# Compressed interaction network over embedded features, followed by a top MLP

A Trainium2 kernel in raw Bass, and a series of changes to it. Each change is traced through the code, then its result is given.

The kernel gathers 39 embeddings per sample with gpsimd and works through 4 chunks of 4 steps, each step covering 32 samples as 512 columns. In each step the vector engine multiplies replicated rows into z_whole or z_full, and the tensor engine contracts the products with turned weights into acc0 and acc1. The split units go through a head made by scalar and a tail made by vector, so that three float32r matmuls replace one. Scalar also drains PSUM into x1, x2 and the per-sample products g_sum, from which the third layer and then the top layers are computed. Semaphore counts, formed by Step.count and Step.place, order the engines, and sync moves x0 and x1 through DRAM to replicate them.

## The inputs

The reference program's inputs, by name, type and shape:

~~~text
dense_ctx: float32 [512, 16]
ids: int32 [512, 39]
tbl_0: float32 [12500, 16]
tbl_1: float32 [1250, 16]
tbl_2: float32 [1250, 16]
tbl_3: float32 [1250, 16]
tbl_4: float32 [1250, 16]
tbl_5: float32 [1250, 16]
tbl_6: float32 [125000, 16]
tbl_7: float32 [1000, 16]
tbl_8: float32 [1250, 16]
tbl_9: float32 [12500, 16]
tbl_10: float32 [1250, 16]
tbl_11: float32 [125000, 16]
tbl_12: float32 [1000, 16]
tbl_13: float32 [125000, 16]
tbl_14: float32 [1000, 16]
tbl_15: float32 [12500, 16]
tbl_16: float32 [12500, 16]
tbl_17: float32 [125000, 16]
tbl_18: float32 [1000, 16]
tbl_19: float32 [125000, 16]
tbl_20: float32 [1250, 16]
tbl_21: float32 [1250, 16]
tbl_22: float32 [1000, 16]
tbl_23: float32 [1000, 16]
tbl_24: float32 [125000, 16]
tbl_25: float32 [12500, 16]
tbl_26: float32 [125000, 16]
tbl_27: float32 [12500, 16]
tbl_28: float32 [1250, 16]
tbl_29: float32 [125000, 16]
tbl_30: float32 [1250, 16]
tbl_31: float32 [12500, 16]
tbl_32: float32 [125000, 16]
tbl_33: float32 [1250, 16]
tbl_34: float32 [125000, 16]
tbl_35: float32 [125000, 16]
tbl_36: float32 [1250, 16]
tbl_37: float32 [1000, 16]
tbl_38: float32 [125000, 16]
W_top1: float32 [400, 512]
b_top1: float32 [512]
W_top2: float32 [512, 256]
b_top2: float32 [256]
W_top3: float32 [256, 1]
L0_rec_W0: float32 [128, 1521]
L0_rec_b0: float32 [128]
L0_rec_W1: float32 [128, 4992]
L0_rec_b1: float32 [128]
L0_rec_W2: float32 [128, 4992]
L0_rec_b2: float32 [128]
~~~

## The kernel

This version passes the check below.

~~~python
from contextlib import ExitStack
import concourse.bass as bass
from concourse import mybir
F32 = mybir.dt.float32
F32R = mybir.dt.float32r
I32 = mybir.dt.int32
U32 = mybir.dt.uint32
ALU = mybir.AluOpType
ACT = mybir.ActivationFunctionType
AX = mybir.AxisListType
P = 128
B, NF, D, H = 512, 39, 16, 128
CH = B // P
SPC = 4
STEPS = CH * SPC
N = B * D // STEPS
BS = N // D
JL, KL = 8, 16
NJ = 5
ND = (NF + 1) // 2
DPT = P // NF
NT0 = -(-ND // DPT)
NK1 = H // KL
ROWS_X0 = NF + ND - 1
JLAST = NF - (NJ - 1) * JL
GB = P // D
GRP = N // P
NG = NF + 1
L0_UNITS = [(t, min(2, NT0 - t)) for t in range(0, NT0, 2)]
def l0_rows(t):
    return NF * min(DPT, ND - DPT * t)
A_UNITS = [(J, K) for K in (0, 2) for J in range(NJ)]
B_UNITS = [(J, K) for K in (4, 6) for J in range(NJ)]
UNITS = ([("A", u) for u in A_UNITS] + [("B", u) for u in B_UNITS])
L0_FIRST = 7
for n_, u_ in enumerate(L0_UNITS):
    UNITS.insert(L0_FIRST + 2 * n_, ("L0", u_))
NU = len(UNITS)
L0_ALL = [i for i, (kind, _) in enumerate(UNITS) if kind == "L0"]
L0_LAST = L0_ALL[-1]
A_LAST = max(i for i, (kind, _) in enumerate(UNITS) if kind == "A")
B_FIRST = min(i for i, (kind, _) in enumerate(UNITS) if kind == "B")
SPLIT_MORE = [i for i in range(0, NU, 2) if i not in L0_ALL] + [21]
SPLIT_LESS = [i for i in SPLIT_MORE if i not in (16, 21)]
def is_split(i, q):
    return i in (SPLIT_MORE if q % SPC < 2 else SPLIT_LESS)
def units_before(q, split):
    return sum(is_split(i, step) == split for step in range(q) for i in range(NU))
SPLIT_PER_CHUNK = units_before(SPC, True)
WHOLE_PER_CHUNK = units_before(SPC, False)
RING_W = 4
RING_F = 2
RING_S = 3
assert SPLIT_PER_CHUNK % RING_S == 0 and SPLIT_PER_CHUNK % RING_F == 0 and WHOLE_PER_CHUNK % RING_W == 0
class Step:
    def __init__(self, c, q, has_next=True):
        self.c, self.q, self.has_next = c, q, has_next
        self.static = isinstance(c, int)
    def count(self, per_step, const):
        return self.c * (SPC * per_step) + (per_step * self.q + const)
    def units(self):
        if self.q == -1:
            return L0_ALL
        rest = [i for i in range(NU) if i not in L0_ALL]
        if not self.has_next:
            return rest
        if self.static and self.c * SPC + self.q == 0:
            return L0_ALL + rest
        return list(range(NU))
    def place(self, i, split, through=0):
        order = self.units()
        upto = order if i is None else order[:order.index(i) + through]
        before = sum(is_split(u, self.q) == split for u in upto)
        if self.q == -1:
            return before, before
        per = SPLIT_PER_CHUNK if split else WHOLE_PER_CHUNK
        const = before + units_before(self.q, split) + sum(is_split(u, -1) == split for u in L0_ALL)
        return self.c * per + const, const
    def done(self, i, split):
        return self.place(i, split, 1)[0]
def wait(eng, sem, value):
    if isinstance(value, int) and value <= 0:
        return
    eng.wait_ge(sem, value)
def build(nc, dense_ctx, ids, tables, w_top1, b_top1, w_top2, b_top2, w_top3, w0, b0, w1, b1, w2, b2,
          ident_in, mask_in, out):
    ctx = ExitStack()
    with ctx:
        def sb(name, shape, dt=F32):
            return ctx.enter_context(nc.sbuf_tensor(name, shape, dt))
        def ps(name):
            return ctx.enter_context(nc.psum_tensor(name, [P, 512], F32))
        def sem(name):
            return ctx.enter_context(nc.semaphore(name))
        x0_dram = nc.dram_tensor("x0_scratch", [ROWS_X0, B * D], F32).ap()
        x1_dram = nc.dram_tensor("x1_scratch", [STEPS, H, N], F32).ap()
        l1_split, l1_whole = ([(u[0], u[1] + m) for i, (kind, u) in enumerate(UNITS) if kind != "L0"
                               and split in (is_split(i, 0), is_split(i, 2)) for m in range(2)]
                              for split in (True, False))
        l1_split.sort(key=lambda t: t[0] == NJ - 1)
        l1_whole.sort(key=lambda t: t[0] == NJ - 1)
        w1_head = sb("w1_head", [P, len(l1_split), H], F32R)
        w1_tail = sb("w1_tail", [P, len(l1_split), H], F32R)
        w1_whole = sb("w1_whole", [P, len(l1_whole), H])
        w0_tiles = sb("w0_tiles", [P, NT0, H])
        w2_tiles = sb("w2_tiles", [P, NF, H])
        ident = sb("ident", [P, P])
        mask = sb("mask", [P, GB])
        bias = sb("bias", [P, 3])
        bias16 = sb("bias16", [P, 1])
        bias_top = sb("bias_top", [P, 6])
        wt3 = sb("wt3", [P, 2])
        g_sum = sb("g_sum", [P, NG, P])
        raw = g_sum[:, 0:NF, :].rearrange("p a b -> p (a b)")
        rep_j = sb("rep_j", [P, 2, NJ, N])
        rep_l0 = sb("rep_l0", [P, 1 + NT0, N])
        rep_x1 = sb("rep_x1", [P, NK1, N])
        z_whole = sb("z_whole", [P, RING_W, 2, N])
        z_bytes = z_whole[:].rearrange("p r t n -> p (r t n)")
        w0_raw = z_bytes[:, 0:NF * NF]
        w0_sym = z_bytes[:, 2048:2048 + ND * NF].rearrange("p (d j) -> p d j", d=ND)
        z_full = sb("z_full", [P, RING_F, 2, N])
        z_head = sb("z_head", [P, RING_S, 2, N], F32R)
        z_tail = sb("z_tail", [P, RING_S, 2, N], F32R)
        idx = sb("idx", [P, NF], I32)
        emb = sb("emb", [P, NF, D])
        x0_sb = sb("x0_sb", [P, P * D])
        x0_p = sb("x0_p", [P, CH * GRP, NF])
        x0_blk = sb("x0_blk", [P, GRP, NG, GB])
        x1_sb = sb("x1_sb", [P, N])
        x2_sb = sb("x2_sb", [P, N])
        x2_p = sb("x2_p", [P, GRP, H])
        z0 = sb("z0", [P, B])
        z1 = sb("z1", [P, B])
        wt1 = rep_j[:, 0, 0:4, :]
        wt2 = rep_l0[:].rearrange("p a n -> p (a n)")[:, 0:4 * 256].rearrange("p (t m) -> p t m", t=4)
        dense = rep_l0[:, 2, 0:CH * 16].rearrange("p (c f) -> p c f", c=CH)
        dense_t = rep_l0[0:16, 3]
        h1 = rep_x1[:, 0:4, :]
        h2 = rep_x1[:, 4:6, :]
        z2 = rep_x1[:, 6, :]
        y_sb = x1_sb[0:1, :]
        acc1 = [ps("acc1_even"), ps("acc1_odd")]
        acc0 = ps("acc0")
        turn_x2_ps = ps("turn_x2")
        turn_x0 = ps("turn_x0")
        g_ps = [ps("g_even"), ps("g_odd")]
        z2_ps = ps("z2_ps")
        h1_ps = [acc1[0], acc0, turn_x0, acc1[1]]
        ld_const, ld_w0, ld_w1, ld_w2, ld_top = sem("ld_const"), sem("ld_w0"), sem("ld_w1"), sem("ld_w2"), sem("ld_top")
        ld_dense = sem("ld_dense")
        ld_idx, gathered = sem("ld_idx"), sem("gathered")
        x0_stored, x1_stored = sem("x0_stored"), sem("x1_stored")
        first_stored, ld_first = sem("first_stored"), sem("ld_first")
        ld_rep_j = [sem("ld_rep_j_even"), sem("ld_rep_j_odd")]
        ld_rep_l0, ld_x1_a, ld_x1_b = sem("ld_rep_l0"), sem("ld_x1_a"), sem("ld_x1_b")
        out_stored = sem("out_stored")
        sp_passed, pe_passed, pool_passed = sem("sp_passed"), sem("pe_passed"), sem("pool_passed")
        w0_staged, w_turned, w_copied, w_tailed = (sem("w0_staged"), sem("w_turned"),
                                                              sem("w_copied"), sem("w_tailed"))
        b2_scaled = sem("b2_scaled")
        whole_ready, whole_used = sem("whole_ready"), sem("whole_used")
        full_ready, head_ready, tail_ready, split_used = (sem("full_ready"), sem("head_ready"), sem("tail_ready"),
                                                          sem("split_used"))
        x1_made, x2_made, z0_made = sem("x1_made"), sem("x2_made"), sem("z0_made")
        emb_turned, x0_made, x0_zeroed, x0_turned, x0p_made = (sem("emb_turned"), sem("x0_made"), sem("x0_zeroed"),
                                                               sem("x0_turned"), sem("x0p_made"))
        blk_ones, blk_made, x2_turned, x2p_made = sem("blk_ones"), sem("blk_made"), sem("x2_turned"), sem("x2p_made")
        g_summed, g_made, z1_made, z2_summed, z2_made = (sem("g_summed"), sem("g_made"), sem("z1_made"),
                                                         sem("z2_summed"), sem("z2_made"))
        dense_turned, dense_made = sem("dense_turned"), sem("dense_made")
        h1_summed, h1_made, h2_summed, h2_made, y_summed, y_made = (
            sem("h1_summed"), sem("h1_made"), sem("h2_summed"), sem("h2_made"), sem("y_summed"), sem("y_made"))
        w1_view = raw.rearrange("h (j k) -> h j k", j=NF).rearrange("h j (l g) -> h j l g", g=NK1)
        turns = []
        def w1_source(J, K):
            return w1_view[:, J * JL:min(J * JL + JL, NF), :, K]
        for a, b_ in ((0, 4), (4, NT0 - 1), (NT0 - 1, NT0)):
            srcs = [w0_sym[:, DPT * t:min(DPT * t + DPT, ND), :].rearrange("p d j -> p (d j)") for t in range(a, b_)]
            turns.append((srcs, l0_rows(a), "w0", a))
        for kind, tiles in (("split", l1_split), ("whole", l1_whole)):
            a = 0
            while a < len(tiles):
                rows = JLAST * KL if tiles[a][0] == NJ - 1 else P
                b_ = a
                while b_ < len(tiles) and b_ - a < 4 and (tiles[b_][0] == NJ - 1) == (rows < P):
                    b_ += 1
                turns.append(([w1_source(*t) for t in tiles[a:b_]], rows, kind, a))
                a = b_
        last_w1_turn = len(turns)
        for a in range(0, NF, 4):
            js = list(range(a, min(a + 4, NF)))
            turns.append(([raw[:, j * H:(j + 1) * H] for j in js], P, "w2", a))
        turn_bank = [turn_x2_ps, g_ps[0], g_ps[1], z2_ps]
        first_bank = [turn_x2_ps, g_ps[0], g_ps[1], turn_x0]
        splits_upto = [sum(t[2] == "split" for t in turns[:g + 1]) for g in range(len(turns))]
        def turn_dst(kind, rows, a, n):
            dst = {"w0": w0_tiles, "split": w1_head, "whole": w1_whole, "w2": w2_tiles}[kind]
            return dst[0:rows, a:a + n, :]
        PE_TURN_X2, PE_G = 5, (9, 11, 13, 15)
        PE_EMB = (3, 8, 13, 18)
        PE_X0P = {3: (7, 12, 17), 4: (7,)}
        PE_DENSE = 10
        PE_Z2 = 19
        Z2_PER_UNIT = 3
        PE_Z2_END = PE_Z2 + -(-NF // Z2_PER_UNIT) - NU
        TAIL_LAG = 2
        DVE_LAG = 5
        LAG = 2
        def x0p_part(q, n):
            return PE_X0P[q].index(n) + (0 if q == 3 else len(PE_X0P[3]))
        def used(eng, st, i):
            split = is_split(i, st.q)
            wait(eng, split_used if split else whole_used, st.done(i, split))
        def k_rows(J):
            return JLAST * KL if J == NJ - 1 else P
        block = ctx.enter_context(nc.Block())
        @block.sync
        def _(sp):
            def settle():
                sp.sem_inc(sp_passed, 1)
            sp.dma_start(ident[:], ident_in).then_inc(ld_const, 16)
            sp.dma_start(mask[:], mask_in).then_inc(ld_const, 16)
            for i, b_ in enumerate((b0, b1, b2)):
                sp.dma_start(bias[:, i:i + 1], b_.rearrange("(p o) -> p o", o=1)).then_inc(ld_const, 16)
            sp.dma_start(w0_raw, w0).then_inc(ld_w0, 16)
            sp.dma_start(raw, w1).then_inc(ld_w1, 16)
            def store_x0(c, cols, semaphore):
                dst = bass.ds(c * (P * D) + cols.start, cols.stop - cols.start)
                sp.dma_start(x0_dram[0:NF, dst], x0_sb[0:NF, cols]).then_inc(semaphore, 16)
                sp.dma_start(x0_dram[NF:ROWS_X0, dst], x0_sb[0:ROWS_X0 - NF, cols]).then_inc(semaphore, 16)
            def load_rep_j(st):
                settle()
                cols = bass.ds(st.count(N, 0), N)
                for J in range(NJ):
                    src = x0_dram[J * JL:(J + 1) * JL, cols].unsqueeze(1).to_broadcast([JL, KL, N])
                    sp.dma_start(rep_j[:, st.q % 2, J], src).then_inc(ld_rep_j[st.q % 2], 16)
            def load_rep_l0(st, tiles, semaphore):
                settle()
                for t in tiles:
                    first = DPT * max(t - 1, 0)
                    n = min(DPT, ND - first)
                    rows = x0_dram[first:first + NF, bass.ds(st.count(N, 0), N)]
                    src = bass.AP(tensor=rows.tensor, offset=rows.offset, dep_tracking_offset=rows.dep_tracking_offset,
                                  ap=[[B * D if t > 0 else 0, n], [B * D, NF], [1, N]])
                    sp.dma_start(rep_l0[0:n * NF, t], src).then_inc(semaphore, 16)
            def mults_done(st, i):
                settle()
                wait(sp, whole_ready, st.done(i, False))
                settle()
                wait(sp, full_ready, st.done(i, True))
                settle()
            def load_x1(st, half, semaphore):
                settle()
                src = x1_dram[bass.ds(st.count(1, 0), 1)].rearrange("s (l g) n -> (s l) g n", g=NK1)
                src = src[:, half * 4:half * 4 + 4, :].rearrange("l g n -> l (g n)").unsqueeze(0).to_broadcast([JL, KL, 4 * N])
                sp.dma_start(rep_x1[:, half * 4:half * 4 + 4, :], src).then_inc(semaphore, 16)
            def store_x1(st):
                wait(sp, x1_made, st.count(1, 1))
                settle()
                dst = x1_dram[bass.ds(st.count(1, 0), 1)].rearrange("s k n -> (s k) n")
                sp.dma_start(dst, x1_sb[:]).then_inc(x1_stored, 16)
                wait(sp, x1_stored, st.count(16, 16))
                settle()
            for t in range(2):
                sp.dma_start(wt3[:, t:t + 1], w_top3[t * P:(t + 1) * P]).then_inc(ld_dense, 16)
            for t in range(6):
                b_ = b_top1[t * P:(t + 1) * P] if t < 4 else b_top2[(t - 4) * P:(t - 3) * P]
                sp.dma_start(bias_top[:, t:t + 1], b_.rearrange("(p o) -> p o", o=1)).then_inc(ld_dense, 16)
            sp.wait_ge(w_turned, last_w1_turn)
            sp.dma_start(raw, w2).then_inc(ld_w2, 16)
            sp.wait_ge(x0_made, 4)
            store_x0(0, slice(0, N), first_stored)
            sp.wait_ge(first_stored, 32)
            load_rep_l0(Step(0, 0), range(3), ld_first)
            load_rep_l0(Step(0, 0), range(3, 1 + NT0), ld_rep_l0)
            store_x0(0, slice(N, P * D), x0_stored)
            load_rep_j(Step(0, 0))
            sp.wait_ge(x0_stored, 32)
            mults_done(Step(0, -1), None)
            load_rep_l0(Step(0, 1), range(1 + NT0), ld_rep_l0)
            store_x1(Step(0, 0))
            load_x1(Step(0, 0), 0, ld_x1_a)
            load_x1(Step(0, 0), 1, ld_x1_b)
            load_rep_j(Step(0, 1))
            store_x1(Step(0, 1))
            mults_done(Step(0, 0), A_LAST)
            load_x1(Step(0, 1), 0, ld_x1_a)
            def step(c, q, has_next=True, chunk_after=False):
                st, prev, nxt = Step(c, q, has_next), Step(c, q - 1), Step(c, q + 1)
                mults_done(prev, None)
                if not has_next:
                    load_x1(st, 1, ld_x1_b)
                    sp.dma_start(wt1[:, 0:3, :], w_top1[0:3 * P].rearrange("(t p) m -> p t m", p=P)).then_inc(ld_top, 16)
                    sp.dma_start(wt1[0:16, 3, :], w_top1[3 * P:3 * P + 16]).then_inc(ld_top, 16)
                    sp.dma_start(wt2, w_top2.rearrange("(t p) m -> p t m", p=P)).then_inc(ld_top, 16)
                    sp.dma_start(dense, dense_ctx.rearrange("(c p) f -> p c f", p=P)).then_inc(ld_top, 16)
                    return
                if q == 3 and chunk_after:
                    wait(sp, x0_stored, c * 32 + 64)
                load_rep_l0(nxt, range(1 + NT0), ld_rep_l0)
                load_x1(st, 1, ld_x1_b)
                load_rep_j(nxt)
                store_x1(nxt)
                mults_done(st, A_LAST)
                load_x1(nxt, 0, ld_x1_a)
                if q == 2 and chunk_after:
                    wait(sp, x0_made, c * 4 + 8)
                    settle()
                    store_x0(c + 1, slice(0, P * D), x0_stored)
            step(0, 1)
            with sp.Fori(0, CH - 1) as c:
                for q in range(2, 6):
                    step(c, q, chunk_after=True)
            for q in range(2, 4):
                step(CH - 1, q, has_next=q < 3)
            sp.wait_ge(y_made, 1)
            sp.dma_start(out.rearrange("b o -> o b"), y_sb).then_inc(out_stored, 16)
            sp.wait_ge(out_stored, 16)
        @block.gpsimd
        def _(pool):
            nc.gpsimd.memset(x0_sb[:], 0.0).then_inc(x0_zeroed, 1)
            def gather(c):
                if not (isinstance(c, int) and c == 0):
                    pool.wait_ge(gathered, c * (16 * NF))
                pool.dma_start(idx[:], ids[bass.ds(c * P, P), :]).then_inc(ld_idx, 16)
                pool.wait_ge(ld_idx, c * 16 + 16)
                if not (isinstance(c, int) and c == 0):
                    pool.wait_ge(emb_turned, c * 4)
                pool.sem_inc(pool_passed, 1)
                for f in range(NF):
                    pool.indirect_dma_start(
                        out=emb[:, f, :], out_offset=None, in_=tables[f],
                        in_offset=bass.IndirectOffsetOnAxis(ap=idx[:, f:f + 1].bitcast(U32), axis=0)
                    ).then_inc(gathered, 16)
            gather(0)
            with pool.Fori(1, CH) as c:
                gather(c)
        @block.tensor
        def _(pe):
            turned = [0]
            def turn_weights(g):
                srcs, rows, kind, _ = turns[g]
                if g >= len(turn_bank):
                    old = g - len(turn_bank)
                    pe.wait_ge(w_copied, old + 1)
                    wait(pe, w_tailed, splits_upto[old])
                for m, src in enumerate(srcs):
                    mm = pe.transpose(turn_bank[g % len(turn_bank)][0:rows, m * P:(m + 1) * P], src, ident[:])
                mm.then_inc(w_turned, 1)
            def turn_first(part):
                for m in range(4):
                    mm = pe.transpose(first_bank[part][0:NF, m * P:(m + 1) * P], emb[:, :, 4 * part + m], ident[:])
                mm.then_inc(emb_turned, 1)
            def turn_emb(c, part):
                if part == 0:
                    pe.wait_ge(gathered, c * (16 * NF) + 16 * NF)
                    wait(pe, x0p_made, c * 4)
                wait(pe, x0_made, c * 4 + part)
                pe.sem_inc(pe_passed, 1)
                for m in range(4):
                    mm = pe.transpose(turn_x0[0:NF, m * P:(m + 1) * P], emb[:, :, 4 * part + m], ident[:])
                mm.then_inc(emb_turned, 1)
            def turn_x0p(c, part):
                if part == 0:
                    pe.wait_ge(x0_made, c * 4 + 4)
                wait(pe, x0p_made, c * 4 + part)
                for m in range(GRP):
                    g = part * GRP + m
                    mm = pe.transpose(turn_x0[:, m * P:(m + 1) * P], x0_sb[:, g * P:(g + 1) * P], ident[:])
                mm.then_inc(x0_turned, 1)
            def unit(st, i):
                kind, u = UNITS[i]
                split = is_split(i, st.q)
                count, at = st.place(i, split)
                slot = at % (RING_S if split else RING_W)
                wait(pe, tail_ready if split else whole_ready, count + 1)
                if kind == "L0":
                    tiles = [(w0_tiles[0:l0_rows(t), t], l0_rows(t), t == 0, t == NT0 - 1)
                             for t in range(u[0], u[0] + u[1])]
                    acc = acc0
                    if i == L0_FIRST:
                        wait(pe, x1_made, st.count(1, 1))
                else:
                    J, K = u
                    tiles = []
                    for m in range(2):
                        r, first = k_rows(J), i == 0 and m == 0
                        last = i == NU - 1 and m == 1
                        if split:
                            n = l1_split.index((J, K + m))
                            tiles.append(((w1_head[0:r, n], w1_tail[0:r, n]), r, first, last))
                        else:
                            tiles.append((w1_whole[0:r, l1_whole.index((J, K + m))], r, first, last))
                    acc = acc1[st.q % 2]
                    if i == 0:
                        wait(pe, x2_made, st.count(1, -1))
                for m, (w, r, first, last) in enumerate(tiles):
                    if split:
                        head, tail = z_head[0:r, slot, m], z_tail[0:r, slot, m]
                        pe.matmul(acc[:], w[0], head, start=first, stop=False)
                        pe.matmul(acc[:], w[0], tail, start=False, stop=False)
                        mm = pe.matmul(acc[:], w[1], head, start=False, stop=last)
                    else:
                        mm = pe.matmul(acc[:], w, z_whole[0:r, slot, m], start=first, stop=last)
                mm.then_inc(split_used if split else whole_used, 1)
            def turn_x2(st):
                wait(pe, x2_made, st.count(1, 1))
                wait(pe, x2p_made, st.count(1, 0))
                for g in range(GRP):
                    mm = pe.transpose(turn_x2_ps[:, g * P:(g + 1) * P], x2_sb[:, g * P:(g + 1) * P], ident[:])
                mm.then_inc(x2_turned, 1)
            def g_products(st, groups):
                if groups[0] == 0:
                    wait(pe, x2p_made, st.count(1, 1))
                    wait(pe, blk_made, st.count(1, 1))
                for g in groups:
                    if g >= 2:
                        pe.wait_ge(g_made, st.count(GRP, g - 1))
                    pe.matmul(g_ps[g % 2][:, 0:NG * GB], x2_p[:, g], x0_blk[:, g].rearrange("p j b -> p (j b)"),
                              start=True, stop=True).then_inc(g_summed, 1)
            def l2_products(c, js):
                if js[0] == 0:
                    wait(pe, g_made, c * (GRP * SPC) + GRP * SPC)
                for j in js:
                    mm = pe.matmul(z2_ps[:, bass.ds(c * P, P)], w2_tiles[:, j], g_sum[:, j, :], start=j == 0, stop=j == NF - 1)
                if js[-1] == NF - 1:
                    mm.then_inc(z2_summed, 1)
            def step(c, q, has_next=True, chunk_next=None):
                st, prev = Step(c, q, has_next), Step(c, q - 1)
                for n, i in enumerate(st.units()):
                    if not has_next and n == PE_DENSE:
                        pe.wait_ge(ld_top, 16 * 4)
                        for m in range(CH):
                            mm = pe.transpose(turn_x0[0:16, m * P:(m + 1) * P], dense[:, m], ident[:])
                        mm.then_inc(dense_turned, 1)
                    if not (st.static and c * SPC + q == 0):
                        if n == PE_TURN_X2:
                            turn_x2(prev)
                        if n in PE_G:
                            g_products(prev, (PE_G.index(n),))
                    if q == 2 and chunk_next is not None and n in PE_EMB:
                        turn_emb(chunk_next, PE_EMB.index(n))
                    if chunk_next is not None and n in PE_X0P.get(q, ()):
                        turn_x0p(chunk_next, x0p_part(q, n))
                    if q in (4, 5):
                        first = (n - PE_Z2 + (q - 4) * NU) * Z2_PER_UNIT
                        if 0 <= first < NF:
                            l2_products(c, range(first, min(first + Z2_PER_UNIT, NF)))
                    unit(st, i)
            pe.wait_ge(ld_const, 16 * 5)
            pe.wait_ge(w0_staged, 2 * ND - 1)
            for g in range(last_w1_turn):
                if turns[g][2] != "w0":
                    pe.wait_ge(ld_w1, 16)
                turn_weights(g)
            pe.wait_ge(ld_w2, 16)
            for g in range(last_w1_turn, len(turns)):
                turn_weights(g)
            pe.wait_ge(ld_dense, 16 * 8)
            pe.wait_ge(w_copied, len(turns))
            wait(pe, w_tailed, splits_upto[-1])
            pe.wait_ge(gathered, 16 * NF)
            for part in range(4):
                turn_first(part)
            first = Step(0, -1)
            for i in first.units():
                unit(first, i)
            for part in range(SPC):
                turn_x0p(0, part)
            step(0, 0)
            step(0, 1)
            with pe.Fori(0, CH - 1) as c:
                for q in range(2, 6):
                    step(c, q, chunk_next=c + 1)
            for q in range(2, 4):
                step(CH - 1, q, has_next=q < 3)
            last = Step(CH - 1, 3, False)
            def top1(m, t, **flags):
                rhs = (z0[:], z1[:], z2, dense_t)[t]
                w = wt1[0:16, 3, m * P:(m + 1) * P] if t == 3 else wt1[:, t, m * P:(m + 1) * P]
                return pe.matmul(h1_ps[m][:], w, rhs, **{"start": False, "stop": False, **flags})
            pe.wait_ge(z0_made, STEPS)
            pe.wait_ge(dense_made, 1)
            top1(0, 3, start=True)
            top1(0, 0)
            turn_x2(last)
            top1(1, 3, start=True)
            top1(1, 0)
            g_products(last, (0, 1))
            top1(2, 3, start=True)
            top1(2, 0)
            g_products(last, (2, 3))
            top1(3, 3, start=True)
            top1(3, 0)
            pe.wait_ge(z1_made, CH)
            for m in range(4):
                top1(m, 1)
            l2_products(CH - 1, range(NF))
            pe.wait_ge(z2_made, 1)
            for m in range(4):
                top1(m, 2, stop=True).then_inc(h1_summed, 1)
            for t in range(4):
                pe.wait_ge(h1_made, t + 1)
                for m in range(2):
                    mm = pe.matmul(g_ps[m][:], wt2[:, t, m * P:(m + 1) * P], h1[:, t], start=t == 0, stop=t == 3)
                    if t == 3:
                        mm.then_inc(h2_summed, 1)
            for t in range(2):
                pe.wait_ge(h2_made, t + 1)
                mm = pe.matmul(turn_x2_ps[0:1, :], wt3[:, t:t + 1], h2[:, t], start=t == 0, stop=t == 1)
            mm.then_inc(y_summed, 1)
        @block.vector
        def _(dve):
            dve.wait_ge(ld_w0, 16)
            def diagonal(start, n):
                return w0_raw[:, start:start + (NF + 1) * (n - 1) + 1:NF + 1]
            nc.vector.tensor_copy(w0_sym[:, 0, :], diagonal(0, NF)).then_inc(w0_staged, 1)
            for d in range(1, ND):
                nc.vector.tensor_tensor(w0_sym[:, d, 0:NF - d], diagonal(d, NF - d), diagonal(NF * d, NF - d),
                                        ALU.add).then_inc(w0_staged, 1)
                nc.vector.tensor_tensor(w0_sym[:, d, NF - d:NF], diagonal(NF * (NF - d), d), diagonal(NF - d, d),
                                        ALU.add).then_inc(w0_staged, 1)
            dve.wait_ge(ld_const, 16 * 5)
            nc.vector.tensor_scalar(bias16[:], bias[:, 2:3], float(D), None, ALU.mult).then_inc(b2_scaled, 1)
            for g in range(GRP):
                nc.vector.tensor_copy(x0_blk[:, g, NF, :], mask[:]).then_inc(blk_ones, 1)
            n = 0
            for g, (srcs, rows, kind, a) in enumerate(turns):
                if kind == "split":
                    dve.wait_ge(w_copied, g + 1)
                    m = len(srcs)
                    nc.vector.tensor_tensor(
                        w1_tail[0:rows, a:a + m], turn_bank[g % len(turn_bank)][0:rows, 0:m * P].rearrange(
                            "p (t h) -> p t h", t=m),
                        w1_head[0:rows, a:a + m].bitcast(F32), ALU.subtract).then_inc(w_tailed, 1)
            def operands(st, i):
                kind, u = UNITS[i]
                if kind == "L0":
                    t, n = u
                    r = l0_rows(t)
                    return rep_l0[0:r, 0:1].to_broadcast([r, n, N]), rep_l0[0:r, 1 + t:1 + t + n]
                J, K = u
                return rep_j[:, st.q % 2, J:J + 1].to_broadcast([P, 2, N]), rep_x1[:, K:K + 2]
            def tail(st, i):
                count, at = st.place(i, True)
                slot = at % RING_S
                dve.wait_ge(head_ready, count + 1)
                wait(dve, split_used, count + (1 - RING_S))
                nc.vector.tensor_tensor(z_tail[:, slot], z_full[:, at % RING_F],
                                        z_head[:, slot].bitcast(F32), ALU.subtract).then_inc(tail_ready, 1)
            def product(st, i):
                split = is_split(i, st.q)
                count, at = st.place(i, split)
                slot = at % (RING_F if split else RING_W)
                if st.q == -1 and i == L0_FIRST:
                    dve.wait_ge(ld_first, 16 * 3)
                elif st.q == -1 and UNITS[i][1] == L0_UNITS[1]:
                    dve.wait_ge(ld_rep_l0, 16 * (NT0 - 2))
                elif i == L0_FIRST:
                    dve.wait_ge(ld_rep_l0, st.count(16 * (1 + NT0), 32 * (1 + NT0) - 16 * 3))
                if i == 0:
                    dve.wait_ge(ld_rep_j[st.q % 2], st.c * (16 * NJ * SPC // 2) + 16 * NJ * (st.q // 2 + 1))
                    dve.wait_ge(ld_x1_a, st.count(16, 16))
                if i == B_FIRST:
                    dve.wait_ge(ld_x1_b, st.count(16, 16))
                in0, in1 = operands(st, i)
                rows, tiles = in0.shape[0], in0.shape[1]
                if split:
                    wait(dve, tail_ready, count + (1 - RING_F))
                    nc.vector.tensor_tensor(z_full[:, slot], in0, in1, ALU.mult).then_inc(full_ready, 1)
                else:
                    wait(dve, whole_used, count + (1 - RING_W))
                    nc.vector.tensor_tensor(z_whole[0:rows, slot, 0:tiles], in0, in1, ALU.mult).then_inc(whole_ready, 1)
            def sum_x1(st):
                dve.wait_ge(x1_made, st.count(1, 1))
                nc.vector.tensor_reduce(z0[:, bass.ds(st.count(BS, 0), BS)], x1_sb[:].rearrange("p (b d) -> p b d", d=D),
                                        AX.X, ALU.add).then_inc(z0_made, 1)
            def step(c, q, has_next=True):
                st = Step(c, q, has_next)
                late = []
                order = st.units()
                for n, i in enumerate(order):
                    if is_split(i, q) and len(late) == RING_F:
                        tail(st, late.pop(0))
                    product(st, i)
                    if late and (order.index(late[0]) <= n - TAIL_LAG):
                        tail(st, late.pop(0))
                    if is_split(i, q):
                        late.append(i)
                    if st.static and c * SPC + q == 0 and n == order.index(L0_LAST):
                        sum_x1(st)
                    if has_next and q >= 0 and n == order.index(L0_LAST) + DVE_LAG:
                        sum_x1(Step(c, q + 1))
                for i in late:
                    tail(st, i)
            dve.wait_ge(w_turned, sum(t[2] == "w0" for t in turns))
            step(0, -1)
            step(0, 0)
            step(0, 1)
            with dve.Fori(0, CH - 1) as c:
                for q in range(2, 6):
                    step(c, q)
            for q in range(2, 4):
                step(CH - 1, q, has_next=q < 3)
        @block.scalar
        def _(act):
            act.wait_ge(ld_const, 16 * 5)
            def copy_turned(g):
                srcs, rows, kind, a = turns[g]
                act.wait_ge(w_turned, g + 1)
                m = len(srcs)
                nc.scalar.activation(turn_dst(kind, rows, a, m),
                                     turn_bank[g % len(turn_bank)][0:rows, 0:m * P].rearrange("p (t h) -> p t h", t=m),
                                     ACT.Copy).then_inc(w_copied, 1)
            def copy_x0(bank, part):
                dst = x0_sb[0:NF, :].rearrange("j (b d) -> j b d", d=D)[:, :, 4 * part:4 * part + 4]
                return nc.scalar.activation(dst.rearrange("j b m -> j m b"),
                                            bank[0:NF, :].rearrange("j (m b) -> j m b", m=4), ACT.Copy)
            def copy_emb(c, part):
                if part == 0:
                    wait(act, x0_stored, c * 32)
                    wait(act, x0_turned, c * SPC)
                act.wait_ge(emb_turned, c * 4 + (part + 1))
                copy_x0(turn_x0, part).then_inc(x0_made, 1)
            def copy_x0p(c, part):
                act.wait_ge(x0_turned, c * SPC + (part + 1))
                nc.scalar.activation(x0_p[:, part * GRP:(part + 1) * GRP, :],
                                     turn_x0[:].rearrange("p (g j) -> p g j", g=GRP)[:, :, 0:NF],
                                     ACT.Copy).then_inc(x0p_made, 1)
            def make_x1(st):
                used(act, Step(st.c, st.q - 1), L0_LAST)
                wait(act, x1_stored, st.count(16, 0))
                wait(act, z0_made, st.count(1, 0))
                nc.scalar.activation(x1_sb[:], acc0[:], ACT.Identity, bias=bias[:, 0:1]).then_inc(x1_made, 1)
            def make_x2(st):
                used(act, st, NU - 1)
                wait(act, x2_turned, st.count(1, 0))
                nc.scalar.activation(x2_sb[:], acc1[st.q % 2][:], ACT.Identity, bias=bias[:, 1:2]).then_inc(x2_made, 1)
            def make_blk(st):
                wait(act, g_summed, st.count(GRP, 0))
                part = st.q % SPC
                act.wait_ge(x0p_made, st.count(1, SPC - part))
                for b_ in range(GB):
                    ins = nc.scalar.activation(x0_blk[:, :, 0:NF, b_], x0_p[:, part * GRP:(part + 1) * GRP, :], ACT.Copy,
                                               scale=mask[:, b_:b_ + 1])
                ins.then_inc(blk_made, 1)
            def make_x2p(st):
                act.wait_ge(x2_turned, st.count(1, 1))
                wait(act, g_summed, st.count(GRP, 0))
                nc.scalar.activation(x2_p[:], turn_x2_ps[:].rearrange("p (g h) -> p g h", g=GRP),
                                     ACT.Copy).then_inc(x2p_made, 1)
            def copy_g(st, groups):
                if st.q % SPC == 0 and groups[0] == 0:
                    assert PE_Z2_END <= PE_G[0]
                    wait(act, z2_summed, st.c + st.q // SPC)
                for g in groups:
                    act.wait_ge(g_summed, st.count(GRP, g + 1))
                    b_ = (st.q % SPC) * BS + g * GB
                    nc.scalar.activation(g_sum[:, :, b_:b_ + GB],
                                         g_ps[g % 2][:, 0:NG * GB].rearrange("p (j b) -> p j b", b=GB),
                                         ACT.Copy).then_inc(g_made, 1)
            def make_z1(c):
                act.wait_ge(g_made, c * (SPC * GRP) + SPC * GRP)
                nc.scalar.activation(z1[:, bass.ds(c * P, P)], g_sum[:, NF, :], ACT.Copy).then_inc(z1_made, 1)
            def head(st, i):
                count, at = st.place(i, True)
                slot = at % RING_S
                act.wait_ge(full_ready, count + 1)
                wait(act, split_used, count + (1 - RING_S))
                nc.scalar.activation(z_head[:, slot], z_full[:, at % RING_F], ACT.Copy).then_inc(head_ready, 1)
            def step(c, q, has_next=True, chunk_next=None):
                st, prev = Step(c, q, has_next), Step(c, q - 1)
                first = st.static and c * SPC + q == 0
                order = st.units()
                for n, i in enumerate(order):
                    if is_split(i, q):
                        head(st, i)
                    if not first:
                        if n == 2:
                            make_x2(prev)
                        if n == 3:
                            make_blk(prev)
                        if n == PE_TURN_X2 + LAG:
                            make_x2p(prev)
                        if n - LAG in PE_G:
                            copy_g(prev, (PE_G.index(n - LAG),))
                    if q == 2 and chunk_next is not None and n - LAG in PE_EMB:
                        copy_emb(chunk_next, PE_EMB.index(n - LAG))
                    if chunk_next is not None and n - LAG in PE_X0P.get(q, ()):
                        copy_x0p(chunk_next, x0p_part(q, n - LAG))
                    if not has_next and n == PE_DENSE + LAG:
                        act.wait_ge(dense_turned, 1)
                        nc.scalar.activation(dense_t, turn_x0[0:16, :], ACT.Copy).then_inc(dense_made, 1)
                    if has_next and n == order.index(L0_LAST) + LAG:
                        make_x1(Step(c, q + 1))
                    if q == 4 and n == PE_G[-1] + LAG + 1:
                        make_z1(c)
            for g in range(len(turns)):
                copy_turned(g)
            act.wait_ge(x0_zeroed, 1)
            for part in range(4):
                act.wait_ge(emb_turned, part + 1)
                copy_x0(first_bank[part], part).then_inc(x0_made, 1)
            make_x1(Step(0, 0))
            for part in range(SPC):
                copy_x0p(0, part)
            act.wait_ge(blk_ones, GRP)
            act.wait_ge(b2_scaled, 1)
            step(0, 0)
            step(0, 1)
            with act.Fori(0, CH - 1) as c:
                for q in range(2, 6):
                    step(c, q, chunk_next=c + 1)
            for q in range(2, 4):
                step(CH - 1, q, has_next=q < 3)
            last = Step(CH - 1, 3, False)
            make_x2(last)
            make_blk(last)
            make_x2p(last)
            copy_g(last, (0, 1))
            copy_g(last, (2, 3))
            make_z1(CH - 1)
            act.wait_ge(z2_summed, CH)
            nc.scalar.activation(z2, z2_ps[:], ACT.Identity, bias=bias16[:]).then_inc(z2_made, 1)
            for t in range(4):
                act.wait_ge(h1_summed, t + 1)
                nc.scalar.activation(h1[:, t], h1_ps[t][:], ACT.Relu, bias=bias_top[:, t:t + 1]).then_inc(h1_made, 1)
            for t in range(2):
                act.wait_ge(h2_summed, t + 1)
                nc.scalar.activation(h2[:, t], g_ps[t][:], ACT.Relu, bias=bias_top[:, 4 + t:5 + t]).then_inc(h2_made, 1)
            act.wait_ge(y_summed, 1)
            nc.scalar.activation(y_sb, turn_x2_ps[0:1, :], ACT.Copy).then_inc(y_made, 1)
def kernel(**inputs):
    import numpy as _np
    import concourse.bacc as _bacc
    from concourse import mybir as _mybir
    from concourse.bass_utils import run_bass_kernel_spmd as _run
    nc = _bacc.Bacc("TRN2", target_bir_lowering=False, num_devices=1)
    arrays = {}
    def take(name, a):
        a = _np.ascontiguousarray(a)
        arrays[f"in_{name}"] = a
        return nc.dram_tensor(f"in_{name}", a.shape, _mybir.dt.from_np(a.dtype), kind="ExternalInput").ap()
    ap = {name: take(name, a) for name, a in inputs.items()}
    ident = take("ident", _np.eye(128, dtype=_np.float32))
    mask = take("mask", _np.repeat(_np.eye(8, dtype=_np.float32), 16, axis=0))
    out = nc.dram_tensor("out", (512, 1), _mybir.dt.float32, kind="ExternalOutput").ap()
    build(nc, ap["dense_ctx"], ap["ids"], [ap[f"tbl_{f}"] for f in range(39)], ap["W_top1"], ap["b_top1"],
          ap["W_top2"], ap["b_top2"], ap["W_top3"], ap["L0_rec_W0"], ap["L0_rec_b0"], ap["L0_rec_W1"],
          ap["L0_rec_b1"], ap["L0_rec_W2"], ap["L0_rec_b2"], ident, mask, out)
    r = _run(nc, [arrays], core_ids=[0])
    return r.results[0]["out"]
~~~

## The check

Each version is built for the chip and then run in the instruction-level simulator with its race detector on. The run must end, and the outputs must be finite and agree with the reference within bounds. A version can fail by a data race (a PSUM bank conflict among them), a semaphore race, a deadlock, NaN or inf, wrong values, a read of memory that it has not written, or a refusal by the build. The simulator fills memory that was never written with NaN and refuses most reads of bytes that still belong to an earlier tile.

## Change 1, to the kernel above

~~~diff
--- before.py
+++ after.py
@@ -149,9 +149,9 @@
         h1_ps = [acc1[0], acc0, turn_x0, acc1[1]]
         ld_const, ld_w0, ld_w1, ld_w2, ld_top = sem("ld_const"), sem("ld_w0"), sem("ld_w1"), sem("ld_w2"), sem("ld_top")
         ld_dense = sem("ld_dense")
-        ld_idx, gathered = sem("ld_idx"), sem("gathered")
+        ld_idx, ld_idx_first, gathered = sem("ld_idx"), sem("ld_idx_first"), sem("gathered")
         x0_stored, x1_stored = sem("x0_stored"), sem("x1_stored")
-        first_stored, ld_first = sem("first_stored"), sem("ld_first")
+        first_stored, ld_first, ld_second = sem("first_stored"), sem("ld_first"), sem("ld_second")
         ld_rep_j = [sem("ld_rep_j_even"), sem("ld_rep_j_odd")]
         ld_rep_l0, ld_x1_a, ld_x1_b = sem("ld_rep_l0"), sem("ld_x1_a"), sem("ld_x1_b")
         out_stored = sem("out_stored")
@@ -201,12 +201,15 @@
         PE_EMB = (3, 8, 13, 18)
         PE_X0P = {3: (7, 12, 17), 4: (7,)}
         PE_DENSE = 10
-        PE_Z2 = 19
-        Z2_PER_UNIT = 3
+        PE_Z2 = 18
+        Z2_PER_UNIT = 4
         PE_Z2_END = PE_Z2 + -(-NF // Z2_PER_UNIT) - NU
         TAIL_LAG = 2
         DVE_LAG = 5
         LAG = 2
+        def x0_parts(bank, part):
+            dst = x0_sb[0:NF, :].rearrange("j (b d) -> j b d", d=D)[:, :, 4 * part:4 * part + 4]
+            return dst.rearrange("j b m -> j m b"), bank[0:NF, :].rearrange("j (m b) -> j m b", m=4)
         def x0p_part(q, n):
             return PE_X0P[q].index(n) + (0 if q == 3 else len(PE_X0P[3]))
         def used(eng, st, i):
@@ -219,6 +222,7 @@
         def _(sp):
             def settle():
                 sp.sem_inc(sp_passed, 1)
+            sp.dma_start(idx[:], ids[0:P, :]).then_inc(ld_idx_first, 16)
             sp.dma_start(ident[:], ident_in).then_inc(ld_const, 16)
             sp.dma_start(mask[:], mask_in).then_inc(ld_const, 16)
             for i, b_ in enumerate((b0, b1, b2)):
@@ -273,7 +277,8 @@
             store_x0(0, slice(0, N), first_stored)
             sp.wait_ge(first_stored, 32)
             load_rep_l0(Step(0, 0), range(3), ld_first)
-            load_rep_l0(Step(0, 0), range(3, 1 + NT0), ld_rep_l0)
+            load_rep_l0(Step(0, 0), range(3, 5), ld_second)
+            load_rep_l0(Step(0, 0), range(5, 1 + NT0), ld_rep_l0)
             store_x0(0, slice(N, P * D), x0_stored)
             load_rep_j(Step(0, 0))
             sp.wait_ge(x0_stored, 32)
@@ -319,13 +324,13 @@
             sp.wait_ge(out_stored, 16)
         @block.gpsimd
         def _(pool):
-            nc.gpsimd.memset(x0_sb[:], 0.0).then_inc(x0_zeroed, 1)
             def gather(c):
-                if not (isinstance(c, int) and c == 0):
+                if isinstance(c, int) and c == 0:
+                    pool.wait_ge(ld_idx_first, 16)
+                else:
                     pool.wait_ge(gathered, c * (16 * NF))
-                pool.dma_start(idx[:], ids[bass.ds(c * P, P), :]).then_inc(ld_idx, 16)
-                pool.wait_ge(ld_idx, c * 16 + 16)
-                if not (isinstance(c, int) and c == 0):
+                    pool.dma_start(idx[:], ids[bass.ds(c * P, P), :]).then_inc(ld_idx, 16)
+                    pool.wait_ge(ld_idx, c * 16)
                     pool.wait_ge(emb_turned, c * 4)
                 pool.sem_inc(pool_passed, 1)
                 for f in range(NF):
@@ -512,6 +517,7 @@
             mm.then_inc(y_summed, 1)
         @block.vector
         def _(dve):
+            nc.vector.memset(x0_sb[:], 0.0).then_inc(x0_zeroed, 1)
             dve.wait_ge(ld_w0, 16)
             def diagonal(start, n):
                 return w0_raw[:, start:start + (NF + 1) * (n - 1) + 1:NF + 1]
@@ -556,9 +562,11 @@
                 if st.q == -1 and i == L0_FIRST:
                     dve.wait_ge(ld_first, 16 * 3)
                 elif st.q == -1 and UNITS[i][1] == L0_UNITS[1]:
-                    dve.wait_ge(ld_rep_l0, 16 * (NT0 - 2))
+                    dve.wait_ge(ld_second, 16 * 2)
+                elif st.q == -1 and UNITS[i][1] == L0_UNITS[2]:
+                    dve.wait_ge(ld_rep_l0, 16 * (NT0 - 4))
                 elif i == L0_FIRST:
-                    dve.wait_ge(ld_rep_l0, st.count(16 * (1 + NT0), 32 * (1 + NT0) - 16 * 3))
+                    dve.wait_ge(ld_rep_l0, st.count(16 * (1 + NT0), 32 * (1 + NT0) - 16 * 5))
                 if i == 0:
                     dve.wait_ge(ld_rep_j[st.q % 2], st.c * (16 * NJ * SPC // 2) + 16 * NJ * (st.q // 2 + 1))
                     dve.wait_ge(ld_x1_a, st.count(16, 16))
@@ -594,6 +602,10 @@
                         sum_x1(Step(c, q + 1))
                 for i in late:
                     tail(st, i)
+            for part in (1, 3):
+                dve.wait_ge(emb_turned, part + 1)
+                dst, src = x0_parts(first_bank[part], part)
+                nc.vector.tensor_copy(dst, src).then_inc(x0_made, 1)
             dve.wait_ge(w_turned, sum(t[2] == "w0" for t in turns))
             step(0, -1)
             step(0, 0)
~~~

The change loads the first idx through sync, zeroes x0_sb on vector, adds vector copies of x0 parts 1 and 3, splits the first rep_l0 loads further, and starts l2_products earlier. Two things are to be checked: whether ld_second and ld_rep_l0 reach the awaited counts only with their tiles loaded, and whether x0_made reaches its awaited counts only with the matching x0_sb parts written.

Tiles 0 to 2 of `rep_l0` raise `ld_first` by 48, tiles 3 and 4 raise `ld_second` by 32, and tiles 5 to 7 raise `ld_rep_l0` by 48. The first products ask for 48, 32 and `16 * (NT0 - 4)` = 48. Step s later asks for 128s + 176, which is 48 plus s + 1 loads of 128. These thresholds match.

The vector engine now runs `for part in (1, 3):`, while scalar keeps `for part in range(4):` with `copy_x0(first_bank[part], part)`. For part 1 both wait for `emb_turned` at 2, both read `g_ps[0]` on partitions 0 to 38, and both write the same columns of `x0_sb`. Neither waits for the other. The Trainium skill, "PSUM — Partial Sum Buffer", states that two engines' reads in one bank and quadrant at the same time collide and mostly get wrong data, so a chip can be harmed too.

The doubled copies also make six `x0_made` increments for four parts, so `sp.wait_ge(x0_made, 4)` can pass without part 3. The bank race comes first, at the copies that produce those increments.

Verdict: it fails with a data race.

Result: the version failed with a data race.

~~~text
PsumBankConflict: PSUM bank conflict (core 0): Activation READ(g_even) and the earlier DVE READ(g_even) both use PSUM bank 5, partitions 0-31, and nothing orders them: the earlier instruction is DVE instruction #53 and engine Activation is only synchronized with DVE instructions through #52. Two engines may not access one 2048-byte PSUM bank within the same 32-partition quadrant at the same time, reads included and whether or not their bytes overlap (here partitions 0-38 on DVE and 0-38 on Activation): the bank is one single-ported RAM per partition and the hardware does not arbitrate. On trn2 the NEFF runs to completion and NRT reports TRAINIUM_NC_ERROR_TYPE_PSUM_COLLISION (NRT_EXEC_COMPLETED_WITH_ERR, code 1004), a colliding read can return corrupted data and a colliding Activation or DVE write is mostly dropped; measured for every pairing of a PE write, an Activation read or write and a DVE read or write in one block, clean across quadrants and across banks. Order the two with a semaphore wait, or put them on different banks. (neuron-cc's scheduler fences such pairs, in a pass concourse does not run; Tile serializes the accesses to each PSUM bank.)
[cut]
~~~

## Change 2, to the kernel above

~~~diff
--- before.py
+++ after.py
@@ -149,9 +149,9 @@
         h1_ps = [acc1[0], acc0, turn_x0, acc1[1]]
         ld_const, ld_w0, ld_w1, ld_w2, ld_top = sem("ld_const"), sem("ld_w0"), sem("ld_w1"), sem("ld_w2"), sem("ld_top")
         ld_dense = sem("ld_dense")
-        ld_idx, gathered = sem("ld_idx"), sem("gathered")
+        ld_idx, ld_idx_first, gathered = sem("ld_idx"), sem("ld_idx_first"), sem("gathered")
         x0_stored, x1_stored = sem("x0_stored"), sem("x1_stored")
-        first_stored, ld_first = sem("first_stored"), sem("ld_first")
+        first_stored, ld_first, ld_second = sem("first_stored"), sem("ld_first"), sem("ld_second")
         ld_rep_j = [sem("ld_rep_j_even"), sem("ld_rep_j_odd")]
         ld_rep_l0, ld_x1_a, ld_x1_b = sem("ld_rep_l0"), sem("ld_x1_a"), sem("ld_x1_b")
         out_stored = sem("out_stored")
@@ -201,12 +201,15 @@
         PE_EMB = (3, 8, 13, 18)
         PE_X0P = {3: (7, 12, 17), 4: (7,)}
         PE_DENSE = 10
-        PE_Z2 = 19
-        Z2_PER_UNIT = 3
+        PE_Z2 = 18
+        Z2_PER_UNIT = 4
         PE_Z2_END = PE_Z2 + -(-NF // Z2_PER_UNIT) - NU
         TAIL_LAG = 2
         DVE_LAG = 5
         LAG = 2
+        def x0_parts(bank, part):
+            dst = x0_sb[0:NF, :].rearrange("j (b d) -> j b d", d=D)[:, :, 4 * part:4 * part + 4]
+            return dst.rearrange("j b m -> j m b"), bank[0:NF, :].rearrange("j (m b) -> j m b", m=4)
         def x0p_part(q, n):
             return PE_X0P[q].index(n) + (0 if q == 3 else len(PE_X0P[3]))
         def used(eng, st, i):
@@ -219,6 +222,7 @@
         def _(sp):
             def settle():
                 sp.sem_inc(sp_passed, 1)
+            sp.dma_start(idx[:], ids[0:P, :]).then_inc(ld_idx_first, 16)
             sp.dma_start(ident[:], ident_in).then_inc(ld_const, 16)
             sp.dma_start(mask[:], mask_in).then_inc(ld_const, 16)
             for i, b_ in enumerate((b0, b1, b2)):
@@ -273,7 +277,8 @@
             store_x0(0, slice(0, N), first_stored)
             sp.wait_ge(first_stored, 32)
             load_rep_l0(Step(0, 0), range(3), ld_first)
-            load_rep_l0(Step(0, 0), range(3, 1 + NT0), ld_rep_l0)
+            load_rep_l0(Step(0, 0), range(3, 5), ld_second)
+            load_rep_l0(Step(0, 0), range(5, 1 + NT0), ld_rep_l0)
             store_x0(0, slice(N, P * D), x0_stored)
             load_rep_j(Step(0, 0))
             sp.wait_ge(x0_stored, 32)
@@ -319,13 +324,13 @@
             sp.wait_ge(out_stored, 16)
         @block.gpsimd
         def _(pool):
-            nc.gpsimd.memset(x0_sb[:], 0.0).then_inc(x0_zeroed, 1)
             def gather(c):
-                if not (isinstance(c, int) and c == 0):
+                if isinstance(c, int) and c == 0:
+                    pool.wait_ge(ld_idx_first, 16)
+                else:
                     pool.wait_ge(gathered, c * (16 * NF))
-                pool.dma_start(idx[:], ids[bass.ds(c * P, P), :]).then_inc(ld_idx, 16)
-                pool.wait_ge(ld_idx, c * 16 + 16)
-                if not (isinstance(c, int) and c == 0):
+                    pool.dma_start(idx[:], ids[bass.ds(c * P, P), :]).then_inc(ld_idx, 16)
+                    pool.wait_ge(ld_idx, c * 16)
                     pool.wait_ge(emb_turned, c * 4)
                 pool.sem_inc(pool_passed, 1)
                 for f in range(NF):
@@ -512,6 +517,7 @@
             mm.then_inc(y_summed, 1)
         @block.vector
         def _(dve):
+            nc.vector.memset(x0_sb[:], 0.0).then_inc(x0_zeroed, 1)
             dve.wait_ge(ld_w0, 16)
             def diagonal(start, n):
                 return w0_raw[:, start:start + (NF + 1) * (n - 1) + 1:NF + 1]
@@ -556,9 +562,11 @@
                 if st.q == -1 and i == L0_FIRST:
                     dve.wait_ge(ld_first, 16 * 3)
                 elif st.q == -1 and UNITS[i][1] == L0_UNITS[1]:
-                    dve.wait_ge(ld_rep_l0, 16 * (NT0 - 2))
+                    dve.wait_ge(ld_second, 16 * 2)
+                elif st.q == -1 and UNITS[i][1] == L0_UNITS[2]:
+                    dve.wait_ge(ld_rep_l0, 16 * (NT0 - 4))
                 elif i == L0_FIRST:
-                    dve.wait_ge(ld_rep_l0, st.count(16 * (1 + NT0), 32 * (1 + NT0) - 16 * 3))
+                    dve.wait_ge(ld_rep_l0, st.count(16 * (1 + NT0), 32 * (1 + NT0) - 16 * 5))
                 if i == 0:
                     dve.wait_ge(ld_rep_j[st.q % 2], st.c * (16 * NJ * SPC // 2) + 16 * NJ * (st.q // 2 + 1))
                     dve.wait_ge(ld_x1_a, st.count(16, 16))
@@ -594,6 +602,10 @@
                         sum_x1(Step(c, q + 1))
                 for i in late:
                     tail(st, i)
+            for part in (1, 3):
+                dve.wait_ge(emb_turned, part + 1)
+                dst, src = x0_parts(first_bank[part], part)
+                nc.vector.tensor_copy(dst, src).then_inc(x0_made, 1)
             dve.wait_ge(w_turned, sum(t[2] == "w0" for t in turns))
             step(0, -1)
             step(0, 0)
@@ -613,16 +625,13 @@
                 nc.scalar.activation(turn_dst(kind, rows, a, m),
                                      turn_bank[g % len(turn_bank)][0:rows, 0:m * P].rearrange("p (t h) -> p t h", t=m),
                                      ACT.Copy).then_inc(w_copied, 1)
-            def copy_x0(bank, part):
-                dst = x0_sb[0:NF, :].rearrange("j (b d) -> j b d", d=D)[:, :, 4 * part:4 * part + 4]
-                return nc.scalar.activation(dst.rearrange("j b m -> j m b"),
-                                            bank[0:NF, :].rearrange("j (m b) -> j m b", m=4), ACT.Copy)
             def copy_emb(c, part):
                 if part == 0:
                     wait(act, x0_stored, c * 32)
                     wait(act, x0_turned, c * SPC)
                 act.wait_ge(emb_turned, c * 4 + (part + 1))
-                copy_x0(turn_x0, part).then_inc(x0_made, 1)
+                dst, src = x0_parts(turn_x0, part)
+                nc.scalar.activation(dst, src, ACT.Copy).then_inc(x0_made, 1)
             def copy_x0p(c, part):
                 act.wait_ge(x0_turned, c * SPC + (part + 1))
                 nc.scalar.activation(x0_p[:, part * GRP:(part + 1) * GRP, :],
@@ -699,9 +708,10 @@
             for g in range(len(turns)):
                 copy_turned(g)
             act.wait_ge(x0_zeroed, 1)
-            for part in range(4):
+            for part in (0, 2):
                 act.wait_ge(emb_turned, part + 1)
-                copy_x0(first_bank[part], part).then_inc(x0_made, 1)
+                dst, src = x0_parts(first_bank[part], part)
+                nc.scalar.activation(dst, src, ACT.Copy).then_inc(x0_made, 1)
             make_x1(Step(0, 0))
             for part in range(SPC):
                 copy_x0p(0, part)
~~~

The change shares the first chunk's x0 copies between vector and scalar, zeroes x0_sb on vector, loads the first idx through sync, splits the first rep_l0 loads, and starts l2_products earlier. Two things are to be checked: whether each x0_made wait covers all the x0_sb parts its waiter needs, whichever engine wrote them, and whether the ld_second and ld_rep_l0 thresholds match the tiles each product reads.

Chunk 0 makes four `x0_made` increments: vector for parts 1 and 3, scalar for parts 0 and 2. Both `sp.wait_ge(x0_made, 4)` and the tensor engine's `pe.wait_ge(x0_made, c * 4 + 4)` need all four, in whatever order they arrive. No fifth can stand in for one, because `copy_emb(1, 0)` waits for `x0_stored` at 32, and those stores follow the sync engine's wait. From chunk 1 on only scalar writes the parts, and `turn_emb` counts them at `c * 4 + part`. The four entries of `first_bank` are four banks, so the two engines share none.

Tiles 0 to 2 give `ld_first` 48, read by the first L0 unit. Tiles 3 and 4 give `ld_second` 32, read by `L0_UNITS[1]`. Tiles 5 to 7 give `ld_rep_l0` 48, read by the last two units behind a wait for 48. Further loads add 128 each, and step s waits for 128s + 176 = 48 + 128(s + 1). The next load follows `mults_done(Step(0, -1), None)`, so it cannot fill an earlier count.

`gather(0)` waits for `ld_idx_first`, and each later load of `idx` waits for `gathered`. The earlier `l2_products` still wait for all 16 `g_made` increments of their chunk, and they end at position 3 of `step(c, 5)`, before the `copy_g` at position 11 that waits for `z2_summed`.

Verdict: it passes the check.

Result: the version passed the check.

## Change 3, on top of change 2

~~~diff
--- before.py
+++ after.py
@@ -32,7 +32,7 @@
 A_UNITS = [(J, K) for K in (0, 2) for J in range(NJ)]
 B_UNITS = [(J, K) for K in (4, 6) for J in range(NJ)]
 UNITS = ([("A", u) for u in A_UNITS] + [("B", u) for u in B_UNITS])
-L0_FIRST = 7
+L0_FIRST = 8
 for n_, u_ in enumerate(L0_UNITS):
     UNITS.insert(L0_FIRST + 2 * n_, ("L0", u_))
 NU = len(UNITS)
@@ -40,8 +40,8 @@
 L0_LAST = L0_ALL[-1]
 A_LAST = max(i for i, (kind, _) in enumerate(UNITS) if kind == "A")
 B_FIRST = min(i for i, (kind, _) in enumerate(UNITS) if kind == "B")
-SPLIT_MORE = [i for i in range(0, NU, 2) if i not in L0_ALL] + [21]
-SPLIT_LESS = [i for i in SPLIT_MORE if i not in (16, 21)]
+SPLIT_LESS = [i for i in range(1, NU - 1, 2) if i not in L0_ALL]
+SPLIT_MORE = SPLIT_LESS + [4, 18]
 def is_split(i, q):
     return i in (SPLIT_MORE if q % SPC < 2 else SPLIT_LESS)
 def units_before(q, split):
~~~

The change moves the first L0 unit from position 7 to 8 and makes the odd units up to 21, plus 4 and 18 in some steps, the split ones. Two things are to be checked: whether A_LAST and B_FIRST still bound the reads of the two rep_x1 halves that load_x1 refills, and whether the new order of split and whole units leaves the ring waits free of a cycle.

A units stand at 0 to 7, 9 and 11, and B units at 13 and 15 to 23, so `A_LAST` is 11 and `B_FIRST` is 13. A units read `rep_x1` tiles 0 to 3 and B units tiles 4 to 7. `mults_done(st, A_LAST)` counts whole and split products through unit 11, so half 0 is refilled after every A product. Half 1 is refilled after `mults_done(prev, None)`, and unit 13 waits for `ld_x1_b`.

The steps split 13, 13, 11 and 11 units, so a chunk has 48 split and 48 whole. Before the product at position n, vector has issued the tail of every split at n - 3 or earlier, and each step ends by flushing `late`. Whole product k waits for whole k - 4, at n - 4 or earlier, or in an earlier step, so its use needs only tails already issued.

In runs such as 3, 4, 5, `len(late) == RING_F` pops the tail of split k - 2 before product k. Head k waits for the use of split k - 3, whose tail also precedes product k. Every ring wait points backwards, so no cycle forms.

Verdict: it passes the check.

Result: the version passed the check.

## Change 4, on top of change 2

~~~diff
--- before.py
+++ after.py
@@ -48,6 +48,7 @@
     return sum(is_split(i, step) == split for step in range(q) for i in range(NU))
 SPLIT_PER_CHUNK = units_before(SPC, True)
 WHOLE_PER_CHUNK = units_before(SPC, False)
+SUM_PARTS = 8
 RING_W = 4
 RING_F = 2
 RING_S = 3
@@ -123,6 +124,7 @@
         z_head = sb("z_head", [P, RING_S, 2, N], F32R)
         z_tail = sb("z_tail", [P, RING_S, 2, N], F32R)
         idx = sb("idx", [P, NF], I32)
+        summed = sb("summed", [P, BS // SUM_PARTS, D])
         emb = sb("emb", [P, NF, D])
         x0_sb = sb("x0_sb", [P, P * D])
         x0_p = sb("x0_p", [P, CH * GRP, NF])
@@ -485,7 +487,7 @@
                 rhs = (z0[:], z1[:], z2, dense_t)[t]
                 w = wt1[0:16, 3, m * P:(m + 1) * P] if t == 3 else wt1[:, t, m * P:(m + 1) * P]
                 return pe.matmul(h1_ps[m][:], w, rhs, **{"start": False, "stop": False, **flags})
-            pe.wait_ge(z0_made, STEPS)
+            pe.wait_ge(z0_made, SUM_PARTS * STEPS)
             pe.wait_ge(dense_made, 1)
             top1(0, 3, start=True)
             top1(0, 0)
@@ -580,10 +582,6 @@
                 else:
                     wait(dve, whole_used, count + (1 - RING_W))
                     nc.vector.tensor_tensor(z_whole[0:rows, slot, 0:tiles], in0, in1, ALU.mult).then_inc(whole_ready, 1)
-            def sum_x1(st):
-                dve.wait_ge(x1_made, st.count(1, 1))
-                nc.vector.tensor_reduce(z0[:, bass.ds(st.count(BS, 0), BS)], x1_sb[:].rearrange("p (b d) -> p b d", d=D),
-                                        AX.X, ALU.add).then_inc(z0_made, 1)
             def step(c, q, has_next=True):
                 st = Step(c, q, has_next)
                 late = []
@@ -596,10 +594,6 @@
                         tail(st, late.pop(0))
                     if is_split(i, q):
                         late.append(i)
-                    if st.static and c * SPC + q == 0 and n == order.index(L0_LAST):
-                        sum_x1(st)
-                    if has_next and q >= 0 and n == order.index(L0_LAST) + DVE_LAG:
-                        sum_x1(Step(c, q + 1))
                 for i in late:
                     tail(st, i)
             for part in (1, 3):
@@ -640,8 +634,17 @@
             def make_x1(st):
                 used(act, Step(st.c, st.q - 1), L0_LAST)
                 wait(act, x1_stored, st.count(16, 0))
-                wait(act, z0_made, st.count(1, 0))
+                wait(act, z0_made, st.count(SUM_PARTS, 0))
                 nc.scalar.activation(x1_sb[:], acc0[:], ACT.Identity, bias=bias[:, 0:1]).then_inc(x1_made, 1)
+            def sum_x1(st, part):
+                if part == 0:
+                    act.wait_ge(x1_made, st.count(1, 1))
+                wait(act, z0_made, st.count(SUM_PARTS, part))
+                for m in range(BS // SUM_PARTS):
+                    b_ = part * (BS // SUM_PARTS) + m
+                    ins = nc.scalar.activation(summed[:, m], x1_sb[:, b_ * D:(b_ + 1) * D], ACT.Copy,
+                                               accum_out=z0[:, bass.ds(st.count(BS, b_), 1)])
+                ins.then_inc(z0_made, 1)
             def make_x2(st):
                 used(act, st, NU - 1)
                 wait(act, x2_turned, st.count(1, 0))
@@ -703,6 +706,10 @@
                         nc.scalar.activation(dense_t, turn_x0[0:16, :], ACT.Copy).then_inc(dense_made, 1)
                     if has_next and n == order.index(L0_LAST) + LAG:
                         make_x1(Step(c, q + 1))
+                    if first and n < SUM_PARTS:
+                        sum_x1(st, n)
+                    if has_next and 0 <= n - (NU - SUM_PARTS) < SUM_PARTS:
+                        sum_x1(Step(c, q + 1), n - (NU - SUM_PARTS))
                     if q == 4 and n == PE_G[-1] + LAG + 1:
                         make_z1(c)
             for g in range(len(turns)):
~~~

The change moves sum_x1 from vector to scalar, as eight parts of activations that write z0 through accum_out and a scratch buffer, summed. Two things are to be checked: whether each make_x1 comes, in scalar program order, after all the sum_x1 parts whose z0_made count it awaits, and whether one z0_made increment per part covers every z0 column that part writes.

In the first step the order is 7, 9, 11, 13, 0, 1, 2 and so on, so `order.index(L0_LAST)` is 3 and `make_x1(Step(c, q + 1))` stands at n = 5. For `Step(0, 1)` its wait is `st.count(SUM_PARTS, 0)` = 8. The line `sum_x1(st, n)` issues part n at n = 0 to 7, below `make_x1` in the loop body. When scalar reaches that wait, only parts 0 to 4 precede it, so `z0_made` stops at 5. Parts 5 to 7 are behind the wait in the same queue, and scalar waits for itself.

Head of unit 2, at n = 6, is never issued, so `head_ready` stays 1. Vector then stops in that unit's tail, `tail_ready` stays 1, and the tensor engine waits for 2 before unit 2. Sync waits for `x1_made` at 2 in `store_x1(Step(0, 1))`.

Each part runs four activations over columns 4p to 4p + 3 and counts the last. Scalar's queue is strict FIFO in the Trainium skill, "PSUM — Partial Sum Buffer", so that increment is no fault. The self-wait alone stops the kernel.

Verdict: it deadlocks.

Result: the version deadlocked.

~~~text
DeadlockException: Deadlock detected!
simulate(): machine quiescent with 58 timeline(s) still parked — deadlock:
  core 0 I-1130: parked on DeviceAcquire { device: Engine { engine: PE, component: WAIT_STAGE }, role: OTHER, parts: DeviceParts { mask: 65535, mode: 0 } }
  core 0 I-1130: parked on SemWait { wait: SyncWait { sync_type: semaphore, id: 132, ant_name: Some("tail_ready"), wait_mode: sem_ge_imm, wait_value: Some(2), wait_reg: None }, receive_overhead_ns: 29 }
  core 0 I-1131: parked on DeviceAcquire { device: Engine { engine: PE, component: WAIT_STAGE }, role: OTHER, parts: DeviceParts { mask: 65535, mode: 0 } }
  core 0 I-1132: parked on DeviceAcquire { device: Engine { engine: PE, component: WAIT_STAGE }, role: OTHER, parts: DeviceParts { mask: 65535, mode: 0 } }
[cut]
~~~
